# Attention phase: one-time fills of the key-stack tail and the value tile moved from the vector engine to GpSimd, with their own semaphore

A Trainium2 kernel in raw Bass, reviewed for correctness before it was run.

## The reference

~~~python
import numpy as np
import jax
import jax.numpy as jnp
def _softmax(x, axis=-1):
    return jax.nn.softmax(x, axis=axis)
def _gelu(x):
    return jax.nn.gelu(x, approximate=True)
def _silu(x):
    return jax.nn.silu(x)
def _sigmoid(x):
    return jax.nn.sigmoid(x)
def _layernorm(x, axis=-1, eps=1e-05):
    m = jnp.mean(x, axis=axis, keepdims=True)
    v = jnp.var(x, axis=axis, keepdims=True)
    return (x - m) / jnp.sqrt(v + eps)
def _scatter_add(tgt, idx, src, axis=0):
    return tgt.at[idx].add(src)
def _segment_sum(src, seg, n):
    return jax.ops.segment_sum(src, seg, n)
kernel_name = 'mk_lm_tower_d1_tok_ids1024_r4_519e41'
def setup_inputs(seed: int=0):
    np.random.seed(seed)
    _w = jnp.asarray
    def _rec_inputs():
        import jax
        import jax.numpy as jnp
        _rk = jax.random.key(seed)
        x = jax.random.randint(jax.random.fold_in(_rk, 1), (8, 1024), 0, 64, jnp.int32)
        return x
    x = _rec_inputs()
    def _L0_tok_setup():
        import jax, jax.numpy as jnp
        import numpy as np
        N_FFT = 64
        HOP = 64
        NUM_FREQ = N_FFT // 2 + 1
        def _stft_mag(sig, window):
            L = sig.shape[1]
            pad = N_FFT // 2
            x = jnp.pad(sig, ((0, 0), (pad, pad)), mode='reflect')
            n_frames = 1 + L // HOP
            idx = jnp.arange(n_frames)[:, None] * HOP + jnp.arange(N_FFT)[None, :]
            frames = x[:, idx] * window
            spec = jnp.fft.rfft(frames, axis=-1)
            r, im = (spec.real, spec.imag)
            m2 = r * r + im * im
            mag = jnp.where(m2 == 0, 0.0, jnp.sqrt(jnp.where(m2 == 0, 1.0, m2)))
            return (mag, n_frames)
        def _linear_interp_last(feat, out_len):
            in_len = feat.shape[-1]
            coord = jnp.clip((jnp.arange(out_len) + 0.5) * (in_len / out_len) - 0.5, 0.0, in_len - 1.0)
            i0 = jnp.floor(coord).astype(jnp.int32)
            i1 = jnp.minimum(i0 + 1, in_len - 1)
            w = (coord - i0).astype(feat.dtype)
            return feat[..., i0] * (1.0 - w) + feat[..., i1] * w
        key = jax.random.key(seed)
        k0, k1, k2 = jax.random.split(key, 3)
        B, L, V, d_model = (2, 256, 64, 256)
        d_emb = int(d_model * 0.7)
        d_stft = d_model - d_emb
        input_ids = jax.random.randint(k0, (B, L), 0, V)
        emb_table = jax.random.normal(k1, (V, d_emb), jnp.float32) * 0.02
        proj_w = jax.random.normal(k2, (d_stft, V * NUM_FREQ), jnp.float32) * 0.02
        proj_b = jnp.zeros((d_stft,), jnp.float32)
        n = jnp.arange(N_FFT, dtype=jnp.float32)
        window = 0.5 * (1.0 - jnp.cos(2.0 * jnp.pi * n / N_FFT))
        return {'input_ids': input_ids, 'emb_table': emb_table, 'proj_w': proj_w, 'proj_b': proj_b, 'window': window}
    _L0_tok_all = _L0_tok_setup()
    _L0_tok_in = {k: v for k, v in _L0_tok_all.items() if k in ('emb_table', 'proj_w', 'proj_b', 'window')}
    del _L0_tok_all
    def _L0_attn_setup():
        import jax, jax.numpy as jnp
        import numpy as np
        import math
        N_HEADS = 16
        ROPE_BASE = 10000.0
        def build_rope_cache(seq_len, head_dim):
            theta = ROPE_BASE ** (-jnp.arange(0, head_dim, 2, dtype=jnp.float32) / head_dim)
            seq = jnp.arange(seq_len, dtype=jnp.float32)
            freqs = jnp.einsum('i,j->ij', seq, theta)
            return (jnp.sin(freqs), jnp.cos(freqs))
        def apply_rope(x, sin, cos):
            sin = sin[None, :, None, :]
            cos = cos[None, :, None, :]
            x1, x2 = (x[..., ::2], x[..., 1::2])
            return jnp.concatenate([x1 * cos - x2 * sin, x1 * sin + x2 * cos], axis=-1)
        key = jax.random.key(seed)
        ks = jax.random.split(key, 6)
        B, T, C = (2, 512, 256)
        s = 1.0 / math.sqrt(C)
        return {'x': jax.random.normal(ks[0], (B, T, C), dtype=jnp.float32), 'Wq': jax.random.normal(ks[1], (C, C), dtype=jnp.float32) * s, 'bq': jnp.zeros((C,), dtype=jnp.float32), 'Wk': jax.random.normal(ks[2], (C, C), dtype=jnp.float32) * s, 'bk': jnp.zeros((C,), dtype=jnp.float32), 'Wv': jax.random.normal(ks[3], (C, C), dtype=jnp.float32) * s, 'bv': jnp.zeros((C,), dtype=jnp.float32), 'Wo': jax.random.normal(ks[4], (C, C), dtype=jnp.float32) * s, 'bo': jnp.zeros((C,), dtype=jnp.float32)}
    _L0_attn_all = _L0_attn_setup()
    _L0_attn_in = {k: v for k, v in _L0_attn_all.items() if k in ('Wq', 'bq', 'Wk', 'bk', 'Wv', 'bv', 'Wo', 'bo')}
    del _L0_attn_all
    def _L0_ffn_setup():
        import math
        import jax, jax.numpy as jnp
        import numpy as np
        D_MODEL = 256
        D_HIDDEN = 512
        N_EXPERTS = 8
        TOP_K = 2
        CAPACITY_FACTOR = 1.25
        def _moe_forward(x, w_router, w_gate, w_down):
            B, T, D = x.shape
            N = B * T
            xf = x.reshape(N, D)
            logits = xf.astype(jnp.float32) @ w_router.T
            gates = jax.nn.softmax(logits, axis=-1)
            topk_gates, topk_idx = jax.lax.top_k(gates, TOP_K)
            expert_mask = jax.nn.one_hot(topk_idx, N_EXPERTS, dtype=jnp.int32).sum(axis=1)
            capacity = math.ceil(N / N_EXPERTS * CAPACITY_FACTOR)
            position_in_expert = jnp.cumsum(expert_mask, axis=0) - 1
            expert_mask = expert_mask * (position_in_expert < capacity)
            keep = jnp.take_along_axis(expert_mask, topk_idx, axis=1) > 0
            topk_gates = topk_gates * keep
            topk_gates = topk_gates / (topk_gates.sum(axis=-1, keepdims=True) + 1e-06)
            hidden = jax.nn.silu(xf @ w_gate.T)
            combine = (topk_gates[:, :, None] * jax.nn.one_hot(topk_idx, N_EXPERTS, dtype=topk_gates.dtype)).sum(axis=1)
            y = jnp.zeros((N, D), dtype=x.dtype)
            for e in range(N_EXPERTS):
                y = y + combine[:, e:e + 1] * (hidden @ w_down[e].T)
            return y.reshape(B, T, D)
        key = jax.random.key(seed)
        k0, k1, k2, k3 = jax.random.split(key, 4)
        B, T = (2, 512)
        x = jax.random.normal(k0, (B, T, D_MODEL), dtype=jnp.float32)
        w_router = jax.random.normal(k1, (N_EXPERTS, D_MODEL), dtype=jnp.float32) * 0.02
        w_gate = jax.random.normal(k2, (D_HIDDEN, D_MODEL), dtype=jnp.float32) * 0.02
        w_down = jax.random.normal(k3, (N_EXPERTS, D_MODEL, D_HIDDEN), dtype=jnp.float32) * 0.02
        return {'x': x, 'w_router': w_router, 'w_gate': w_gate, 'w_down': w_down}
    _L0_ffn_all = _L0_ffn_setup()
    _L0_ffn_in = {k: v for k, v in _L0_ffn_all.items() if k in ('w_router', 'w_gate', 'w_down')}
    del _L0_ffn_all
    return {'x': x, 'L0_tok_emb_table': _L0_tok_in['emb_table'], 'L0_tok_proj_w': _L0_tok_in['proj_w'], 'L0_tok_proj_b': _L0_tok_in['proj_b'], 'L0_tok_window': _L0_tok_in['window'], 'L0_attn_Wq': _L0_attn_in['Wq'], 'L0_attn_bq': _L0_attn_in['bq'], 'L0_attn_Wk': _L0_attn_in['Wk'], 'L0_attn_bk': _L0_attn_in['bk'], 'L0_attn_Wv': _L0_attn_in['Wv'], 'L0_attn_bv': _L0_attn_in['bv'], 'L0_attn_Wo': _L0_attn_in['Wo'], 'L0_attn_bo': _L0_attn_in['bo'], 'L0_ffn_w_router': _L0_ffn_in['w_router'], 'L0_ffn_w_gate': _L0_ffn_in['w_gate'], 'L0_ffn_w_down': _L0_ffn_in['w_down']}
def reference(x, L0_tok_emb_table, L0_tok_proj_w, L0_tok_proj_b, L0_tok_window, L0_attn_Wq, L0_attn_bq, L0_attn_Wk, L0_attn_bk, L0_attn_Wv, L0_attn_bv, L0_attn_Wo, L0_attn_bo, L0_ffn_w_router, L0_ffn_w_gate, L0_ffn_w_down):
    import jax
    import jax.numpy as jnp
    def _L0_tok_ref(input_ids, emb_table, proj_w, proj_b, window):
        import jax, jax.numpy as jnp
        import numpy as np
        N_FFT = 64
        HOP = 64
        NUM_FREQ = N_FFT // 2 + 1
        def _stft_mag(sig, window):
            L = sig.shape[1]
            pad = N_FFT // 2
            x = jnp.pad(sig, ((0, 0), (pad, pad)), mode='reflect')
            n_frames = 1 + L // HOP
            idx = jnp.arange(n_frames)[:, None] * HOP + jnp.arange(N_FFT)[None, :]
            frames = x[:, idx] * window
            spec = jnp.fft.rfft(frames, axis=-1)
            r, im = (spec.real, spec.imag)
            m2 = r * r + im * im
            mag = jnp.where(m2 == 0, 0.0, jnp.sqrt(jnp.where(m2 == 0, 1.0, m2)))
            return (mag, n_frames)
        def _linear_interp_last(feat, out_len):
            in_len = feat.shape[-1]
            coord = jnp.clip((jnp.arange(out_len) + 0.5) * (in_len / out_len) - 0.5, 0.0, in_len - 1.0)
            i0 = jnp.floor(coord).astype(jnp.int32)
            i1 = jnp.minimum(i0 + 1, in_len - 1)
            w = (coord - i0).astype(feat.dtype)
            return feat[..., i0] * (1.0 - w) + feat[..., i1] * w
        B, L = input_ids.shape
        V = emb_table.shape[0]
        word_embeds = emb_table[input_ids]
        sig = jax.nn.one_hot(input_ids, V, dtype=jnp.float32)
        sig = jnp.transpose(sig, (0, 2, 1)).reshape(B * V, L)
        mag, T = _stft_mag(sig, window)
        feat = mag.reshape(B, V, T, NUM_FREQ).transpose(0, 3, 1, 2)
        feat = feat.reshape(B, NUM_FREQ * V, T)
        up = _linear_interp_last(feat, L)
        stft_feat = jnp.transpose(up, (0, 2, 1))
        stft_enc = stft_feat @ proj_w.T + proj_b
        return jnp.concatenate([word_embeds, stft_enc], axis=-1)
    def _L0_attn_ref(x, Wq, bq, Wk, bk, Wv, bv, Wo, bo):
        import jax, jax.numpy as jnp
        import numpy as np
        import math
        N_HEADS = 16
        ROPE_BASE = 10000.0
        def build_rope_cache(seq_len, head_dim):
            theta = ROPE_BASE ** (-jnp.arange(0, head_dim, 2, dtype=jnp.float32) / head_dim)
            seq = jnp.arange(seq_len, dtype=jnp.float32)
            freqs = jnp.einsum('i,j->ij', seq, theta)
            return (jnp.sin(freqs), jnp.cos(freqs))
        def apply_rope(x, sin, cos):
            sin = sin[None, :, None, :]
            cos = cos[None, :, None, :]
            x1, x2 = (x[..., ::2], x[..., 1::2])
            return jnp.concatenate([x1 * cos - x2 * sin, x1 * sin + x2 * cos], axis=-1)
        B, T, C = x.shape
        H = N_HEADS
        D = C // H
        q = (x @ Wq.T + bq).reshape(B, T, H, D)
        k = (x @ Wk.T + bk).reshape(B, T, H, D)
        v = (x @ Wv.T + bv).reshape(B, T, H, D)
        sin, cos = build_rope_cache(T, D)
        q = apply_rope(q, sin, cos)
        k = apply_rope(k, sin, cos)
        scores = jnp.einsum('bqhd,bkhd->bhqk', q, k) / math.sqrt(D)
        causal = jnp.tril(jnp.ones((T, T), dtype=bool))
        scores = jnp.where(causal[None, None], scores, -jnp.inf)
        probs = jax.nn.softmax(scores, axis=-1)
        out = jnp.einsum('bhqk,bkhd->bqhd', probs, v).reshape(B, T, C)
        return out @ Wo.T + bo
    def _L0_ffn_ref(x, w_router, w_gate, w_down):
        import math
        import jax, jax.numpy as jnp
        import numpy as np
        D_MODEL = 256
        D_HIDDEN = 512
        N_EXPERTS = 8
        TOP_K = 2
        CAPACITY_FACTOR = 1.25
        def _moe_forward(x, w_router, w_gate, w_down):
            B, T, D = x.shape
            N = B * T
            xf = x.reshape(N, D)
            logits = xf.astype(jnp.float32) @ w_router.T
            gates = jax.nn.softmax(logits, axis=-1)
            topk_gates, topk_idx = jax.lax.top_k(gates, TOP_K)
            expert_mask = jax.nn.one_hot(topk_idx, N_EXPERTS, dtype=jnp.int32).sum(axis=1)
            capacity = math.ceil(N / N_EXPERTS * CAPACITY_FACTOR)
            position_in_expert = jnp.cumsum(expert_mask, axis=0) - 1
            expert_mask = expert_mask * (position_in_expert < capacity)
            keep = jnp.take_along_axis(expert_mask, topk_idx, axis=1) > 0
            topk_gates = topk_gates * keep
            topk_gates = topk_gates / (topk_gates.sum(axis=-1, keepdims=True) + 1e-06)
            hidden = jax.nn.silu(xf @ w_gate.T)
            combine = (topk_gates[:, :, None] * jax.nn.one_hot(topk_idx, N_EXPERTS, dtype=topk_gates.dtype)).sum(axis=1)
            y = jnp.zeros((N, D), dtype=x.dtype)
            for e in range(N_EXPERTS):
                y = y + combine[:, e:e + 1] * (hidden @ w_down[e].T)
            return y.reshape(B, T, D)
        return _moe_forward(x, w_router, w_gate, w_down)
    h = _L0_tok_ref(x, L0_tok_emb_table, L0_tok_proj_w, L0_tok_proj_b, L0_tok_window)
    h = h + _L0_attn_ref(_layernorm(h, axis=-1), L0_attn_Wq, L0_attn_bq, L0_attn_Wk, L0_attn_bk, L0_attn_Wv, L0_attn_bv, L0_attn_Wo, L0_attn_bo)
    h = h + _L0_ffn_ref(_layernorm(h, axis=-1), L0_ffn_w_router, L0_ffn_w_gate, L0_ffn_w_down)
    return h
_drawn_inputs = setup_inputs
def setup_inputs(seed=0):
    import zlib
    import numpy as np
    out = dict(_drawn_inputs(seed))
    spreads = {'L0_tok_proj_b': (0.0, 0.1),
     'L0_attn_bq': (0.0, 0.39),
     'L0_attn_bk': (0.0, 0.584),
     'L0_attn_bv': (0.0, 0.1),
     'L0_attn_bo': (0.0, 0.1)}
    factors = {}
    for name, (base, spread) in spreads.items():
        noise = np.random.default_rng([zlib.crc32(name.encode()), seed]).standard_normal(out[name].shape)
        drawn = base * np.exp(spread * noise) if base else spread * noise
        out[name] = jnp.asarray(drawn.astype(out[name].dtype))
    for name, factor in factors.items():
        out[name] = (out[name] * factor).astype(out[name].dtype)
    return out
~~~

## The kernel before

This version passed the check below.

Parts that the change does not touch are left out, as marked.

~~~python
import concourse.bass as bass
from concourse import mybir
from contextlib import ExitStack
F32 = mybir.dt.float32
BF16 = mybir.dt.bfloat16
I32 = mybir.dt.int32
U32 = mybir.dt.uint32
ALU = mybir.AluOpType
ACT = mybir.ActivationFunctionType
AX = mybir.AxisListType
B, T, V, D = 8, 1024, 64, 256
P = 128
NT = T // P
NFFT, NFRAME, NFREQ = 64, 17, 33
DEMB = 179
DST = D - DEMB
BF = B * NFRAME
NH, HD, HALF = 16, 16, 8
GH, NG = 4, 4
NE, HID, CAP = 8, 512, 1280
NTOK = B * T
NTILE = NTOK // P
NSLOT = NE * CAP
SCALE = HD ** -0.5
EPS = 1e-5
STACK = 6 * HD
VW = 32
# ... lines 28 to 30 left out
HEAD_TILES = [
# ... lines 32 to 37 left out
PV_ORDER = [
# ... lines 39 to 44 left out
NSTEP = len(HEAD_TILES)
STEPS = NG * NSTEP
TILES_OF_STEP = [4, 4, 4, 4, 2]
TILES_OF_GROUP = sum(TILES_OF_STEP)
# ... lines 49 to 61 left out
MAXB = max_banks()
MAX_FROM, MAX_TILES = 3, 13
# ... lines 64 to 67 left out
POST_USES = {(2, k): [("aT", k)] for k in range(4)} | {(3, k): [("wo", k)] for k in range(4)} \
    | {(11, k): [("x2T", k)] for k in range(4)} | {(12, 0): [("logit", 0)]}
QK_ORDER = (4, 5, 0, 1, 6, 7, 2, 3)
PRE_USES = {(1, k): [("emb", k)] for k in range(4)} | {(6, k): [("xT", k)] for k in range(4)} \
    | {(7 + k // 4, k % 4): [("qk", QK_ORDER[k])] for k in range(8)} \
    | {(9, k): [("v", 2 * k), ("v", 2 * k + 1)] for k in range(2)}
ROTARY = dict(zip([(s, k) for s in range(8, 14) for k in range(TILES_OF_STEP[s % NSTEP])],
                  [1, 1, 1, 1, 1, 2, 1, 1, 1, 0, 1, 1, 1, 1, 1, 1, 1, 1, 1, 1, 0, 0]))
STORES = {(10, 1): (1, 0), (11, 0): (0, 0), (13, 0): (0, 1), (14, 0): (1, 1)}
# ... lines 77 to 108 left out
SEGMENTS = {
# ... lines 110 to 117 left out
ACT_USES = ("emb", "xT", "qk", "aT", "x2T")
NB = 3
# ... lines 120 to 142 left out
def build(nc, ins, out):
# ... lines 144 to 146 left out
    with top:
        def dram(name, shape, dt):
            return nc.dram_tensor(name, shape, dt, kind="Internal").ap()
        scratch = {
            "parts": dram("parts", [B, 2, 3, HD, NH, T], BF16),
            "h": dram("h_rows", [NTOK, D], F32),
            "h2": dram("h2", [NTOK, D], F32),
# ... lines 154 to 157 left out
        for name, shape, dt in (("zcat", [P, B, DST], F32), ("logits", [P, NTILE, NE], F32),
                                ("ident", [P, P], F32), ("b16", [P, 5, P], BF16),
                                ("iota", [P, V + 2 + NE + P], F32)):
            keep[name] = top.enter_context(nc.sbuf_tensor(name, shape, dt))
# ... lines 162 to 167 left out
def features(nc, scratch, keep, x_frames, pw, window, c_dft, c_ident, c_mask, c_iota):
    ctx = ExitStack()
    with ctx:
        def sb(name, shape, dt=F32):
            return ctx.enter_context(nc.sbuf_tensor(name, shape, dt))
        def sem(name):
            return ctx.enter_context(nc.semaphore(name))
        PER = 7
        groups = [(a, min(PER, BF - a)) for a in range(0, BF, PER)]
        W = 2 * NFREQ
# ... lines 178 to 191 left out
        bank = [ctx.enter_context(nc.psum_tensor(f"f_bank{i}", [P, 512], F32)) for i in range(2)]
        zbank = ctx.enter_context(nc.psum_tensor("zbank", [P, 512], F32))
        tbank = [ctx.enter_context(nc.psum_tensor(f"tbank{i}", [P, 512], F32)) for i in range(2)]
# ... lines 195 to 276 left out
def attention(nc, scratch, keep, x_tok, emb, pb, wq, bq, wk, bk, wv, bv, wo, bo, wr, c_interp, c_rope):
    ctx = ExitStack()
    with ctx:
        def sb(name, shape, dt=F32):
            return ctx.enter_context(nc.sbuf_tensor(name, shape, dt))
        def sem(name):
            return ctx.enter_context(nc.semaphore(name))
        def psum(name, shape):
            return ctx.enter_context(nc.psum_tensor(name, shape, F32))
        ident = keep["ident"]
        identb, mask_q, mask_k = keep["b16"][:, 0, :], keep["b16"][:, 1, :], keep["b16"][:, 2, :]
        KE = V + NFRAME + 1
        e_lhs = sb("e_lhs", [KE, T])
        ids = e_lhs[0:V, :].bitcast(I32)
        e_rhs = sb("e_rhs", [KE, D])
        iota_p = keep["iota"][:, V:V + 1]
        rope = sb("rope", [P, 2, T])
        wq_sb, wk_sb, wv_sb, wo_sb = (sb(n, [P, 2, D]) for n in ("wq_sb", "wk_sb", "wv_sb", "wo_sb"))
        wr_sb = sb("wr_sb", [P, 2, NE])
        qk_bias = sb("qk_bias", [P, 2, 2])
        bv_sb, bo_sb = sb("bv_sb", [P, D]), sb("bo_sb", [P, D])
        h = sb("h", [P, NT, D])
        hp = sb("hp", [P, NT, D])
        xn = sb("xn", [P, NT, D])
        stats = sb("stats", [P, 2, NT, 6])
        mv = sb("mv", [P, 2, NT, 2])
        var, guess, newton = (sb(n, [P, 2, NT]) for n in ("var", "guess", "newton"))
        rstd = sb("rstd", [P, 2, 2, NT])
        half_bits = sb("half_bits", [P, 2, NT], I32)
        guess_bits = sb("guess_bits", [P, 2, NT], I32)
        xnT = sb("xnT", [P, 2, T])
        qk = sb("qk", [P, 2, 2, T])
        rot = sb("rot", [P, 2, 2, T // 2])
        turned = sb("turned", [P, 2, 2, T // 2])
        parts = sb("parts_sb", [P, 2, 3, 2, T // 2], BF16)
        qs = sb("qs", [P, 2, GH, T], BF16)
        ks = sb("ks", [P, 2, GH, T], BF16)
        vals = sb("vals", [P, NT, NH, VW])
        vnext = sb("vnext", [P, NT, NH, HD])
        probs = sb("probs", [P, 2, GH, T])
        mx = sb("mx", [P, NT, GH])
        mx2 = sb("mx2", [P, NT // 2, GH])
        mparts = sb("mparts", [P, 2, GH, NT], BF16)
        mrest = sb("mrest", [P, NT, GH])
        mT = sb("mT", [2 * GH * NT, P], BF16)
        sums = sb("sums", [P, 2, 512])
        rec = sb("rec", [P, 4, GH, 1])
        attn = sb("attn", [P, NT, D])
        ring = [psum(f"ring{i}", [P, 512]) for i in range(NB)]
        st = [psum(f"st{i}", [P, T]) for i in range(2)]
        pv = psum("pv", [P, 512])
        emb_in = sem("emb_in")
        weights_in, ids_in, set_once, e_ready = sem("weights_in"), sem("ids_in"), sem("set_once"), sem("e_ready")
        ring_filled, ring_freed_act, ring_freed_dve = sem("ring_filled"), sem("ring_freed_act"), sem("ring_freed_dve")
        stats_done, aggr_done, rstd_done, normed = ([sem(f"{n}{i}") for i in range(2)] for n in
                                                    ("stats_done", "aggr_done", "rstd_done", "normed"))
        h_out, hp_in, hp_biased, h2_out, xn2_out = sem("h_out"), sem("hp_in"), sem("hp_biased"), sem("h2_out"), sem("xn2_out")
        rot_dve, rot_pool = sem("rot_dve"), sem("rot_pool")
        parts_out = [sem("q_parts_out"), sem("k_parts_out")]
        stack_in = sem("stack_in")
        st_done, exp_done, pv_done, pv_half, pv_freed = (sem("st_done"), sem("exp_done"), sem("pv_done"),
                                                         sem("pv_half"), sem("pv_freed"))
        max_joined, m_hi, m_diff, m_parts, m_rows = (
            sem("max_joined"), sem("m_hi"), sem("m_diff"), sem("m_parts"), sem("m_rows"))
        rec_done, vals_in = sem("rec_done"), sem("vals_in")
        ROT = 10
        LOADS = 6
        NTILES = NG * TILES_OF_GROUP
        N_W = 10
        block = ctx.enter_context(nc.Block())
        def wait_freed(eng, rg, use):
            act_reads, n = rg.freed(use)
            wait_for(eng, ring_freed_act if act_reads else ring_freed_dve, n)
        def take(pe, rg, use):
            n = rg.at[use]
            if n >= NB:
                wait_freed(pe, rg, rg.uses[n - NB])
            elif n == 0:
                wait_for(pe, ring_freed_act, rg.start[1])
                wait_for(pe, ring_freed_dve, rg.start[2])
            return ring[n % NB]
        def filled(eng, rg, use):
            eng.wait_ge(ring_filled, rg.filled(use))
            return ring[rg.at[use] % NB]
        def rotary(eng, ops, rg, b, i, c, buf, rot_sem, start, n):
            cols = slice(c * 512, (c + 1) * 512)
            x1, x2 = qk[:, i, 0, cols], qk[:, i, 1, cols]
            cos, sin = rope[:, 0, cols], rope[:, 1, cols]
            t1, t2, both = rot[:, buf, 0, :], rot[:, buf, 1, :], rot[:, buf]
            if n == 0:
                wait_freed(eng, rg, ("qk", 4 * i + 2 * c + 1))
# ... lines 368 to 393 left out
        DVE_ROT, FIRST_ROT = [(0, 0), (1, 1)], [(0, 0), (0, 1), (1, 1)]
# ... lines 395 to 411 left out
        def _(sp):
# ... lines 413 to 425 left out
            def stacks(b, g):
# ... lines 427 to 432 left out
                for row, term, n in ((0, 0, 3), (3, 1, 2), (5, 2, 1)):
                    for i, buf in enumerate((qs, ks)):
                        terms = (slice(0, n), slice(term, term + 1))[i]
                        src = scratch["parts"][bass.ds(b, 1), i, terms, :, g * GH:(g + 1) * GH, :]
                        src = src.rearrange("o s d h t -> (o s) d h t")
                        if i == 1:
                            src = src.to_broadcast([n, HD, GH, T])
                        sp.dma_start(buf[row * HD:(row + n) * HD, g % 2, :, :], src).then_inc(stack_in, 16)
            def shift_rows(rg, g):
                wait_freed(sp, rg, ("mT", g))
                sp.dma_start(qs[STACK:STACK + 2, g % 2, :, :], mT[:]).then_inc(m_rows, 16)
            def load_hp(b):
                wait_for(sp, h2_out, 16 * b)
# ... lines 446 to 465 left out
                shift_rows(rg, 1)
                stacks(b, 2)
                if post:
                    store_h2(rg, b - 1)
                shift_rows(rg, 2)
                stacks(b, 3)
                if post:
                    store_xn2(b - 1)
                shift_rows(rg, 3)
                if pre:
                    stacks(b + 1, 0)
                    shift_rows(rg, NG)
            rg = Ring("pro")
            load_ids(rg, 0)
            sp.dma_start(e_lhs[V:KE, :], c_interp).then_inc(emb_in, 16)
            sp.wait_ge(set_once, 1)
            sp.dma_start(e_rhs[0:V, 0:DEMB], emb).then_inc(emb_in, 16)
            sp.dma_start(e_rhs[KE - 1:KE, DEMB:D], pb).then_inc(emb_in, 16)
            for dst, src in w_rows:
                sp.dma_start(dst, src).then_inc(weights_in, 16)
            store_h(rg, 0)
            for i, c in ((0, 0), (0, 1), (1, 0), (1, 1)):
                store_parts(sp, 0, i, c)
            stacks(0, 0)
            shift_rows(rg, NG)
            body(0, Ring("first"), True, False)
            with sp.Fori(1, B - 1) as b:
                body(b, Ring("mid", b), True, True)
            body(B - 1, Ring("last", B - 1), False, True)
            load_hp(B - 1)
            store_h2(Ring("end"), B - 1)
            store_xn2(B - 1)
            sp.wait_ge(h2_out, 16 * B)
            sp.wait_ge(xn2_out, 16 * B)
            sp.wait_ge(h_out, 16 * B)
            sp.wait_ge(m_rows, 16 * NG * B)
            sp.wait_ge(stack_in, 16 * LOADS * NG * B)
        @block.gpsimd
        def _(pool):
            pool.wait_ge(weights_in, 16 * N_W)
            def copy_values(rg, b, g):
                if rg:
                    wait_freed(pool, rg, ("v", 3))
                wait_for(pool, pv_done, (b - 1) * STEPS + (g + 1) * NSTEP)
                pool.nop(nofuse=True)
                nc.gpsimd.tensor_copy(vals[:, :, g * GH:(g + 1) * GH, 0:HD],
                                      vnext[:, :, g * GH:(g + 1) * GH, :]).then_inc(vals_in, 1)
            def turn(rg, b, i, c):
                for n in range(ROT):
                    rotary(pool, nc.gpsimd, rg, b, i, c, 1, *turn_start(b, i, c), n)
            def add_bias(b):
                pool.wait_ge(hp_in, 16 * (b + 1))
                nc.gpsimd.tensor_tensor(hp[:], hp[:], bo_sb[:].unsqueeze(1).to_broadcast([P, NT, D]),
                                        ALU.add).then_inc(hp_biased, 1)
            def body(b, rg, pre, post):
                if post:
                    copy_values(None, b, 3)
                    add_bias(b - 1)
                if pre:
                    turn(rg, b + 1, 1, 0)
                    copy_values(rg, b + 1, 0)
                    turn(rg, b + 1, 0, 1)
                    for g in (1, 2):
                        copy_values(rg, b + 1, g)
            pool.wait_ge(set_once, 4)
            turn(Ring("pro"), 0, 1, 0)
            for g in range(NG):
                copy_values(Ring("pro"), 0, g)
            body(0, Ring("first"), True, False)
            with pool.Fori(1, B - 1) as b:
                body(b, Ring("mid", b), True, True)
            body(B - 1, Ring("last", B - 1), False, True)
            add_bias(B - 1)
        @block.scalar
        def _(act):
            def evac(rg, use, b):
                name, k = use
                src = filled(act, rg, use)[:]
                if name == "emb":
                    if k == 0:
                        wait_for(act, h_out, 16 * b)
                        wait_for(act, stats_done[0], NT * b)
                        wait_for(act, normed[0], NT * b)
                    nc.scalar.activation(h[:, 2 * k:2 * k + 2, :].rearrange("p t d -> p (t d)"), src,
                                         ACT.Copy).then_inc(ring_freed_act, 1)
                elif name == "qk":
                    i, c, half = k // 4, k // 2 % 2, k % 2
                    nc.scalar.activation(qk[:, i, half, c * 512:(c + 1) * 512], src, ACT.Identity,
                                         bias=qk_bias[:, i, half:half + 1]).then_inc(ring_freed_act, 1)
                else:
                    nc.scalar.activation(xnT[:, :, 256 * k:256 * (k + 1)], src.rearrange("p (c t) -> p c t", c=2),
                                         ACT.Copy).then_inc(ring_freed_act, 1)
            def exps(b, s, k, done):
                t = s % NSTEP
                act.wait_ge(st_done, b * NTILES + done + 1)
                if k == 0:
                    wait_for(act, pv_done, b * STEPS + s - 1)
                dst = probs[:, s % 2, k, :] if t < NSTEP - 1 else probs[:, s % 2, 2 * k:2 * k + 2, 0:512]
                src = st[done % 2][:] if t < NSTEP - 1 else st[done % 2][:].rearrange("p (h q) -> p h q", h=2)
                nc.scalar.activation(dst, src, ACT.Exp, scale=SCALE).then_inc(exp_done, 1)
            def copy_sums(b, g, half):
                if g < 0:
                    b, g = b - 1, NG - 1
                if half == 0:
                    act.wait_ge(pv_half, b * NG + g + 1)
                else:
                    act.wait_ge(pv_done, b * STEPS + (g + 1) * NSTEP)
                wait_for(act, rec_done, 2 * NG * b + 2 * g + half - 1)
                nc.scalar.activation(sums[:, half, :], pv[:], ACT.Copy).then_inc(pv_freed, 1)
            def body(b, rg, pre, post):
                done = 0
                for s in range(STEPS):
                    for k in range(TILES_OF_STEP[s % NSTEP]):
                        exps(b, s, k, done)
                        done += 1
                        if k == 1:
                            for g, half in copied_in(s, post):
                                copy_sums(b, g, half)
                        if pre and (s, k) in STORES:
                            store_parts(act, b + 1, *STORES[s, k])
                        for use in extra_uses(s, k, pre, post):
                            if by_act(use):
                                evac(rg, use, b + 1 if (s, k) in PRE_USES else b - 1)
            rg = Ring("pro")
            for name in ("emb", "xT"):
                for k in range(4):
                    evac(rg, (name, k), 0)
            act.wait_ge(weights_in, 16 * N_W)
            for k in QK_ORDER:
                evac(rg, ("qk", k), 0)
            body(0, Ring("first"), True, False)
            with act.Fori(1, B - 1) as b:
                body(b, Ring("mid", b), True, True)
            body(B - 1, Ring("last", B - 1), False, True)
            copy_sums(B, -1, 1)
            rg = Ring("end")
            for name in ("aT", "x2T"):
                for k in range(4):
                    evac(rg, (name, k), B - 1)
        @block.vector
        def _(dve):
            nc.vector.memset(e_rhs[:], 0.0).then_inc(set_once, 1)
            nc.vector.memset(ks[STACK:STACK + 32, :, :, :], -1.0).then_inc(set_once, 1)
            nc.vector.memset(vals[:], 0.0).then_inc(set_once, 1)
            dve.wait_ge(set_once, 3)
            nc.vector.memset(vals[:, :, :, HD:HD + 1], 1.0).then_inc(set_once, 1)
            def norm_stats(rg, b, f, tiles):
                for t in tiles:
                    wait_freed(dve, rg, (("emb", "wo")[f], t // 2))
                    nc.vector.bn_stats(stats[:, f, t, :], (h, hp)[f][:, t, :]).then_inc(stats_done[f], 1)
            def deviation(b, f):
                dve.wait_ge(stats_done[f], NT * (b + 1))
                wait_for(dve, normed[f], NT * b)
                dve.nop(nofuse=True)
                for t in range(NT):
                    nc.vector.bn_aggr(mv[:, f, t, :], stats[:, f, t, :]).then_inc(aggr_done[f], 1)
                dve.wait_ge(aggr_done[f], NT * (b + 1))
                n = 12 * b
                def step(ins):
                    ins.then_inc(rstd_done[f], 1)
                step(nc.vector.tensor_scalar(var[:, f], mv[:, f, :, 1], EPS, None, ALU.add))
                dve.wait_ge(rstd_done[f], n + 1)
                step(nc.vector.tensor_scalar(half_bits[:, f], var[:, f].bitcast(I32), 1, None, ALU.arith_shift_right))
                dve.wait_ge(rstd_done[f], n + 2)
                step(nc.vector.tensor_scalar(guess_bits[:, f], half_bits[:, f], -1.0, float(0x5F3759DF),
                                             ALU.mult, ALU.add))
                dve.wait_ge(rstd_done[f], n + 3)
                y = guess_bits[:, f].bitcast(F32)
                for r in range(3):
                    step(nc.vector.tensor_tensor(newton[:, f], y, y, ALU.mult))
                    dve.wait_ge(rstd_done[f], n + 3 * r + 4)
                    step(nc.vector.scalar_tensor_tensor(guess[:, f], newton[:, f], -0.5, var[:, f], ALU.mult, ALU.mult))
                    dve.wait_ge(rstd_done[f], n + 3 * r + 5)
                    step(nc.vector.scalar_tensor_tensor(rstd[:, f, r % 2], guess[:, f], 1.5, y, ALU.add, ALU.mult))
                    dve.wait_ge(rstd_done[f], n + 3 * r + 6)
                    y = rstd[:, f, r % 2]
            def normalise(rg, b, f, tiles):
                if tiles[0] == 0:
                    wait_for(dve, xn2_out, 16 * (b - 2 if f == 0 else b))
                    wait_for(dve, ring_filled, rg.filled(("xT", 3)) if f and ("xT", 3) in rg.at else rg.start[0])
                    dve.nop(nofuse=True)
                for t in tiles:
                    nc.vector.tensor_scalar(xn[:, t, :], (h, hp)[f][:, t, :], mv[:, f, t, 0:1], rstd[:, f, 0, t:t + 1],
                                            ALU.subtract, ALU.mult).then_inc(normed[f], 1)
            def embedding_operands(b):
# ... lines 651 to 674 left out
            def scale_half(rg, b, g, half):
# ... lines 676 to 679 left out
                wait_for(dve, ring_freed_dve, rg.start[2] + counts(rg.uses[:n])[2])
                nc.vector.reciprocal(rec[:], src[:, :, :, HD:HD + 1]).then_inc(rec_done, 1)
                dve.wait_ge(rec_done, 2 * NG * b + 2 * g + half + 1)
                dst = attn[:, 4 * half:4 * half + 4, g * GH * HD:(g + 1) * GH * HD]
                nc.vector.tensor_tensor(dst.rearrange("p t (h v) -> p t h v", h=GH), src[:, :, :, 0:HD],
                                        rec[:].to_broadcast([P, 4, GH, HD]), ALU.mult).then_inc(ring_freed_dve, 1)
            def read(rg, use, b):
                name, k = use
                bank = filled(dve, rg, use)
                if name == "v":
                    if k == 0:
                        wait_for(dve, vals_in, NG * b)
                    nc.vector.tensor_tensor(vnext[:, 2 * k:2 * k + 2], bank[:].rearrange("p (t h v) -> p t h v", t=2, h=NH),
                                            bv_sb[:].rearrange("p (h v) -> p h v", h=NH).unsqueeze(1)
                                            .to_broadcast([P, 2, NH, HD]), ALU.add).then_inc(ring_freed_dve, 1)
                elif name == "wo":
                    if k == 0:
# ... lines 697 to 727 left out
                            maxima(rg, g, m)
                        if max_turned(s, k, pre) is not None:
                            shift(rg, b, max_turned(s, k, pre))
                        for use in extra_uses(s, k, pre, post):
                            if not by_act(use):
                                read(rg, use, b + 1 if (s, k) in PRE_USES else b - 1)
                        between(rg, b, s, k, pre, post)
                    for g, half in turns_of(s, post):
                        scale_half(rg, b, g, half)
            rg = Ring("pro")
            embedding_operands(0)
            norm_stats(rg, 0, 0, range(NT))
            deviation(0, 0)
            normalise(rg, 0, 0, range(NT))
            dve.wait_ge(weights_in, 16 * N_W)
            for n in range(ROT):
                dve_rotary(dve, rg, 0, 0, n)
            for k in range(4):
                read(rg, ("v", k), 0)
            for n in range(ROT, 3 * ROT):
                dve_rotary(dve, rg, 0, n // ROT, n % ROT)
            for m in range(len(MAXB)):
                maxima(rg, NG, m)
            shift(rg, -1, NG)
            body(0, Ring("first"), True, False)
            with dve.Fori(1, B - 1) as b:
                body(b, Ring("mid", b), True, True)
            body(B - 1, Ring("last", B - 1), False, True)
            rg = Ring("end")
            scale_half(rg, B, -1, 1)
            for k in range(4):
                read(rg, ("wo", k), B - 1)
            norm_stats(rg, B - 1, 1, range(NT))
            deviation(B - 1, 1)
            normalise(rg, B - 1, 1, range(NT))
            read(rg, ("logit", 0), B - 1)
        @block.tensor
        def _(pe):
            pe.wait_ge(emb_in, 48)
            pe.wait_ge(set_once, 4)
            def turn_rows(bank, k, src):
                for c in range(2):
                    for u in range(2):
                        mm = nc.tensor.transpose(bank[:, (2 * c + u) * P:(2 * c + u + 1) * P],
                                                 src[:, 2 * k + u, c * P:(c + 1) * P], ident[:])
                return mm
            def rows_product(bank, k, w_sb):
                for u in range(2):
                    t = 2 * k + u
                    for c in range(2):
                        mm = nc.tensor.matmul(bank[:, u * D:(u + 1) * D], xnT[:, c, t * P:(t + 1) * P],
                                              w_sb[:, c, :], start=(c == 0), stop=(c == 1))
                return mm
            def extra(rg, use, b):
                name, k = use
                bank = take(pe, rg, use)
                if name == "emb":
                    if k == 0:
                        pe.wait_ge(e_ready, 2 * (b + 1))
                    for u in range(2):
                        t = 2 * k + u
                        mm = nc.tensor.matmul(bank[:, u * D:(u + 1) * D], e_lhs[:, t * P:(t + 1) * P], e_rhs[:],
                                              start=True, stop=True)
                elif name in ("xT", "x2T"):
                    pe.wait_ge(normed[0 if name == "xT" else 1], NT * b + 2 * k + 2)
                    mm = turn_rows(bank, k, xn)
                elif name == "aT":
                    if k == 0:
                        wait_freed(pe, rg, ("turn", -1, 1))
                    mm = turn_rows(bank, k, attn)
                elif name == "qk":
                    i, c, half = k // 4, k // 2 % 2, k % 2
                    if k == QK_ORDER[0]:
                        wait_freed(pe, rg, ("xT", 3))
                    for ch in range(2):
                        mm = nc.tensor.matmul(bank[:], (wq_sb, wk_sb)[i][:, ch, half * P:(half + 1) * P],
                                              xnT[:, ch, c * 512:(c + 1) * 512], start=(ch == 0), stop=(ch == 1))
                elif name == "v":
                    mm = rows_product(bank, k, wv_sb)
# ... lines 807 to 816 left out
            def max_bank(rg, b, g, m):
# ... lines 818 to 822 left out
                for n, h_ in enumerate(heads):
                    mm = nc.tensor.matmul(bank[:, n * w:(n + 1) * w], qs[0:STACK, g % 2, h_, P * i:P * (i + 1)],
                                          ks[0:STACK, g % 2, h_, k0:k0 + w], start=True, stop=(diag is None))
                    if diag is not None:
                        o = n * w + diag - k0
# ... lines 828 to 835 left out
            def score_tile(b, s, k, done):
# ... lines 837 to 841 left out
                for h_ in ([k] if t < NSTEP - 1 else [2 * k, 2 * k + 1]):
                    o = 0 if t < NSTEP - 1 else 512 * (h_ % 2)
                    for (half, j, col) in HEAD_TILES[t]:
                        q0, w = piece_range(half, j)
                        diag = j // 4 == half
                        mm = nc.tensor.matmul(tile[:, o + col:o + col + w], ks[0:STACK + 2, g % 2, h_, P * j:P * (j + 1)],
                                              qs[0:STACK + 2, g % 2, h_, q0:q0 + w], start=True, stop=not diag)
                        if diag:
                            mm = nc.tensor.matmul(tile[:, o + col:o + col + P], identb, mask_k, start=False, stop=True)
                mm.then_inc(st_done, 1)
            def sum_pieces(s, half):
                g, t = divmod(s, NSTEP)
                for (hf, j, col) in PV_ORDER[t][half]:
# ... lines 855 to 857 left out
                    for h_ in range(GH):
                        mm = nc.tensor.matmul(pv[32 * h_:32 * h_ + VW, q0:q0 + w],
                                              vals[:, j, g * GH + h_, :], probs[:, s % 2, h_, col:col + w],
                                              start=first, stop=last)
                return mm
# ... lines 863 to 882 left out
                mm.then_inc(ring_filled, 1)
            def body(b, rg, pre, post):
                done = 0
                for s in range(STEPS):
                    tiles = TILES_OF_STEP[s % NSTEP]
                    for k in range(tiles):
                        score_tile(b, s, k, done)
                        done += 1
                        g, ms = max_range(s, k, pre)
                        for m in ms[:2]:
                            max_bank(rg, b, g, m)
                        if max_turned(s, k, pre) is not None:
                            max_turn(rg, b, max_turned(s, k, pre))
                        extras = [(use, b + 1 if (s, k) in PRE_USES else b - 1) for use in extra_uses(s, k, pre, post)]
                        if tiles == 2:
                            for use, seq in extras:
                                extra(rg, use, seq)
                        if s >= 1 or post:
                            at = (b, s - 1) if s else (b - 1, STEPS - 1)
                            if k == 1:
                                sum_step(*at, 0)
                            if k == (2 if tiles > 2 else 1):
                                sum_step(*at, 1)
                        for m in ms[2:]:
                            max_bank(rg, b, g, m)
                        if tiles > 2:
                            for use, seq in extras:
                                extra(rg, use, seq)
                    for g, half in turns_of(s, post):
                        turn_half(rg, b, g, half)
            rg = Ring("pro")
            for name in ("emb", "xT"):
                for k in range(4):
                    extra(rg, (name, k), 0)
            pe.wait_ge(weights_in, 16 * N_W)
            for k in QK_ORDER:
                extra(rg, ("qk", k), 0)
            for k in range(4):
                extra(rg, ("v", k), 0)
            for m in range(len(MAXB)):
                max_bank(rg, -1, NG, m)
            max_turn(rg, -1, NG)
            body(0, Ring("first"), True, False)
            with pe.Fori(1, B - 1) as b:
                body(b, Ring("mid", b), True, True)
            body(B - 1, Ring("last", B - 1), False, True)
            rg = Ring("end")
            for part in range(2):
                sum_step(B - 1, STEPS - 1, part)
            turn_half(rg, B, -1, 1)
            for name, n in (("aT", 4), ("wo", 4), ("x2T", 4), ("logit", 1)):
                for k in range(n):
                    extra(rg, (name, k), B - 1)
def experts(nc, scratch, keep, wg, wd, out):
    ctx = ExitStack()
    with ctx:
        def sb(name, shape, dt=F32):
            return ctx.enter_context(nc.sbuf_tensor(name, shape, dt))
        def sem(name):
            return ctx.enter_context(nc.semaphore(name))
        def psum(name):
            return ctx.enter_context(nc.psum_tensor(name, [P, 512], F32))
        N = NTILE
        logits = keep["logits"]
        route = {n: sb("r_" + n, [P, N, NE]) for n in
                 ("l", "g", "t", "eq", "sel", "pre", "pos", "ex", "ex2", "first", "second", "e")}
        one = {n: sb("o_" + n, [P, N]) for n in ("mx", "sum", "rs", "n0", "v2", "need", "va", "vb", "wden")}
        slot_f = sb("slot_f", [P, N, 2])
        slot = sb("slot", [P, N, 2], I32)
        weight = sb("weight", [P, N, 2])
        selb = sb("selb", [P, N, NE], BF16)
        spare = keep["iota"][:, V + 1:V + 2]
        ecap = keep["iota"][:, V + 2:V + 2 + NE]
        NC = NSLOT // P
        TG = 8
        slot_hl = sb("slot_hl", [P, 2, N, 2], I32)
        slot_hlf = sb("slot_hlf", [P, 2, N, 2], BF16)
        rows_b = sb("rows_b", [P, P], BF16)
        place_hot = sb("place_hot", [P, 2, TG, 2, P], BF16)
# ... lines 962 to 965 left out
        NX = 8
        idx = sb("idx", [P, NX, 2], I32)
        NXS = 5
# ... lines 969 to 971 left out
        UN = 2
        NU = CAP // (UN * P)
# ... lines 974 to 1231 left out
        def _(sp):
# ... lines 1233 to 1259 left out
            for i in range(NX):
                sp.wait_ge(o_out[i], 16 * (N // NX))
        @block.gpsimd
        def _(pool):
            for gr in range(N // TG):
                hot = tile_hot[:, gr % 2]
                pool.wait_ge(tile_made, gr + 1)
                nc.gpsimd.tensor_tensor(hot[:, :, :, 2, :], hot[:, :, :, 0, :],
                                        c_rows[:, gr * TG:(gr + 1) * TG].unsqueeze(2).unsqueeze(3)
                                        .to_broadcast([P, TG, 2, NC]), ALU.mult).then_inc(tiles_made, 1)
            pool.wait_ge(route_step, marks["tokens"])
            def expert_pair(pair):
                for m in range(2 * NU):
                    n = pair * (2 * NU) + m
                    wait_for(pool, x_turned, n - NXS + 1) if m >= NXS else wait_for(pool, x_turned, pair * (2 * NU))
                    pool.nop(nofuse=True)
                    nc.gpsimd.tensor_copy(xidx[:, m % NXS, :], token[:, bass.ds(n * UN, UN)]).then_inc(idx_set, 1)
                    pool.wait_ge(idx_set, n + 1)
                    pool.nop(nofuse=True)
                    for t in range(UN):
                        nc.gpsimd.indirect_dma_start(
                            xs[:, m % NXS, t, :], None, scratch["xn2"],
                            bass.IndirectOffsetOnAxis(xidx[:, m % NXS, t:t + 1].bitcast(U32), 0)
                            ).then_inc(xs_in[m % NXS], 16)
            expert_pair(0)
            with pool.Fori(1, NE // 2) as pair:
                expert_pair(pair)
            for i in range(2):
                pool.wait_ge(y_out[i], 16 * (n_units // 2))
            def tile_group(q):
                for i in range(NX):
                    n = q * NX + i
                    wait_for(pool, ya_in[i], 32 * q)
                    pool.nop(nofuse=True)
                    nc.gpsimd.tensor_copy(idx[:, i, :], slot[:, bass.ds(n, 1), :].rearrange("p t k -> p (t k)")
                                          ).then_inc(gidx_set, 1)
                for i in range(NX):
                    n = q * NX + i
                    pool.wait_ge(gidx_set, n + 1)
                    wait_for(pool, mixed, n - NX + 1)
                    pool.nop(nofuse=True)
                    for k, dst in enumerate((ya, yb)):
                        nc.gpsimd.indirect_dma_start(
                            dst[:, i, :], None, scratch["yslot"],
                            bass.IndirectOffsetOnAxis(idx[:, i, k:k + 1].bitcast(U32), 0)).then_inc(ya_in[i], 16)
            tile_group(0)
            with pool.Fori(1, N // NX) as q:
                tile_group(q)
def constants(np):
# ... lines 1309 to 1319 left out
    interp[NFRAME] = 1
    theta = f32(10000.0) ** (-np.arange(0, HD, 2, dtype=f32) / f32(HD))
    freqs = (np.arange(T, dtype=f32)[:, None] * theta[None, :]).T.astype(np.float64)
    rope = np.stack([np.repeat(np.cos(freqs), NH, 0), np.repeat(np.sin(freqs), NH, 0)], 1).astype(f32)
# ... lines 1324 to 1334 left out
def kernel(**inputs):
# ... lines 1336 to 1358 left out
    ins = [nc.dram_tensor(k, a.shape, mybir.dt.from_np(a.dtype), kind="ExternalInput").ap() for k, a in arrays.items()]
    out = nc.dram_tensor("out", (NTOK, D), F32, kind="ExternalOutput").ap()
# ... lines 1361 to 1364 left out
~~~

## The change

The attention phase starts with constant fills: zeros in `e_rhs`, -1.0 in the rows of `ks` behind the six-term stack, zeros in `vals`, and a ones column in `vals` that yields the softmax sums. The change leaves only the `e_rhs` fill on the vector engine and gives the two larger tiles to GpSimd, which would otherwise wait for the weights. The vector engine can then begin the embedding operands sooner. A new semaphore `values_set` reports the moved fills, and TensorE waits for it only just before the first score work rather than before the first embedding matmul.

~~~diff
--- before.py
+++ after.py
@@ -324,9 +324,9 @@
         attn = sb("attn", [P, NT, D])
         ring = [psum(f"ring{i}", [P, 512]) for i in range(NB)]
         st = [psum(f"st{i}", [P, T]) for i in range(2)]
         pv = psum("pv", [P, 512])
-        emb_in = sem("emb_in")
+        emb_in, values_set = sem("emb_in"), sem("values_set")
         weights_in, ids_in, set_once, e_ready = sem("weights_in"), sem("ids_in"), sem("set_once"), sem("e_ready")
         ring_filled, ring_freed_act, ring_freed_dve = sem("ring_filled"), sem("ring_freed_act"), sem("ring_freed_dve")
         stats_done, aggr_done, rstd_done, normed = ([sem(f"{n}{i}") for i in range(2)] for n in
                                                     ("stats_done", "aggr_done", "rstd_done", "normed"))
@@ -501,8 +501,12 @@
             sp.wait_ge(m_rows, 16 * NG * B)
             sp.wait_ge(stack_in, 16 * LOADS * NG * B)
         @block.gpsimd
         def _(pool):
+            nc.gpsimd.memset(ks[STACK:STACK + 32, :, :, :], -1.0).then_inc(values_set, 1)
+            nc.gpsimd.memset(vals[:], 0.0).then_inc(values_set, 1)
+            pool.wait_ge(values_set, 2)
+            nc.gpsimd.memset(vals[:, :, :, HD:HD + 1], 1.0).then_inc(values_set, 1)
             pool.wait_ge(weights_in, 16 * N_W)
             def copy_values(rg, b, g):
                 if rg:
                     wait_freed(pool, rg, ("v", 3))
@@ -526,9 +530,9 @@
                     copy_values(rg, b + 1, 0)
                     turn(rg, b + 1, 0, 1)
                     for g in (1, 2):
                         copy_values(rg, b + 1, g)
-            pool.wait_ge(set_once, 4)
+            pool.wait_ge(values_set, 3)
             turn(Ring("pro"), 0, 1, 0)
             for g in range(NG):
                 copy_values(Ring("pro"), 0, g)
             body(0, Ring("first"), True, False)
@@ -604,12 +608,8 @@
                     evac(rg, (name, k), B - 1)
         @block.vector
         def _(dve):
             nc.vector.memset(e_rhs[:], 0.0).then_inc(set_once, 1)
-            nc.vector.memset(ks[STACK:STACK + 32, :, :, :], -1.0).then_inc(set_once, 1)
-            nc.vector.memset(vals[:], 0.0).then_inc(set_once, 1)
-            dve.wait_ge(set_once, 3)
-            nc.vector.memset(vals[:, :, :, HD:HD + 1], 1.0).then_inc(set_once, 1)
             def norm_stats(rg, b, f, tiles):
                 for t in tiles:
                     wait_freed(dve, rg, (("emb", "wo")[f], t // 2))
                     nc.vector.bn_stats(stats[:, f, t, :], (h, hp)[f][:, t, :]).then_inc(stats_done[f], 1)
@@ -763,9 +763,9 @@
             read(rg, ("logit", 0), B - 1)
         @block.tensor
         def _(pe):
             pe.wait_ge(emb_in, 48)
-            pe.wait_ge(set_once, 4)
+            pe.wait_ge(set_once, 1)
             def turn_rows(bank, k, src):
                 for c in range(2):
                     for u in range(2):
                         mm = nc.tensor.transpose(bank[:, (2 * c + u) * P:(2 * c + u + 1) * P],
@@ -918,8 +918,9 @@
             for k in QK_ORDER:
                 extra(rg, ("qk", k), 0)
             for k in range(4):
                 extra(rg, ("v", k), 0)
+            pe.wait_ge(values_set, 3)
             for m in range(len(MAXB)):
                 max_bank(rg, -1, NG, m)
             max_turn(rg, -1, NG)
             body(0, Ring("first"), True, False)
~~~

## The check

The check is the build for the chip, then a run in the instruction-level simulator with its race detector on. The run must end, and the outputs must be finite and agree with the reference within bounds. The ways it can end:

A. it passes
B. a data race: two accesses to the same memory (SBUF, PSUM or DRAM) that nothing orders, a PSUM bank conflict among them
C. a semaphore race: a wait that different increments can meet, or an increment or clear that is not ordered with a wait and can change what the wait sees
D. deadlock or hang: instructions wait on each other for ever, whether the build finds the cycle, the simulator stops, or the run times out
E. NaN or inf turns up in an output or on the way
F. wrong values: finite, but they differ from the reference by more than the check allows
G. a read of memory that was never written or still holds another tile's data, or an access out of bounds
H. the build refuses the kernel: no space, an operand or instruction that the hardware rules do not allow, or a check of the builder such as low-precision accumulation
I. the chip stops the program with an error

## The review, before the run

**`values_set` counts.** GpSimd adds 1 after the `ks` fill, 1 after the `vals` zero fill and 1 after the ones column, so the total is 3. The ones column overlaps the zero fill and is held by `pool.wait_ge(values_set, 2)`, which needs both earlier increments. The waits for 3, on GpSimd and TensorE, need all three. No loop adds to the semaphore and nothing clears it, so no wait can be met by the wrong increment.

**`set_once` counts.** The total drops from 4 to 1. The remaining visible waits are `sp.wait_ge(set_once, 1)` and `pe.wait_ge(set_once, 1)`, and both can be met. No visible wait for 3 or 4 survives.

**`ks`.** GpSimd fills partitions 96 to 127. The stack DMAs write rows 0 to 95, and `mT` goes to `qs`, so the writes are disjoint. The prologue's `max_bank` reads `ks[0:STACK]`. Only `score_tile` reads `STACK + 2` rows, and it comes after `pe.wait_ge(values_set, 3)`. Safe.

**`vals`.** `copy_values` runs after GpSimd's wait for 3. TensorE reads `vals` in `sum_pieces`, behind its own wait. Safe.

**Operands.** GpSimd memsets SBUF only, at start partitions 96 and 0, in bf16 and fp32. This touches no PSUM and allocates no new SBUF. One more semaphore on roughly forty is harmless. The fill values are unchanged, so the numerics are unchanged.

**Deadlock.** The first two fills precede every GpSimd wait and depend on nothing, and the ones column waits only for their two increments. TensorE's new wait sits after its `v` products, and GpSimd needs none of those to finish the fills.

**`e_rhs`, the place that deserves the least trust.** DVE's first instruction is `nc.vector.memset(e_rhs[:], 0.0).then_inc(set_once, 1)`, covering 82 partitions by 256 columns. The next DVE work is now `embedding_operands(0)`, whose body is not shown.

TensorE waits `pe.wait_ge(e_ready, 2 * (b + 1))`, so two operand preparations are made per sequence. One must be the one-hot in `e_lhs[0:V]`. The other must place `zcat` for that sequence in `e_rhs`, rows 64 to 80, columns 179 to 255. The visible DMAs fill only `e_rhs[0:V, 0:DEMB]` and the bias row, and no other engine's visible code writes the `zcat` part. DVE therefore very likely writes inside a region it has just memset.

Before the change, `dve.wait_ge(set_once, 3)` stood between the two writes. It was put there for `vals`, but it also covered the `e_rhs` fill. That wait has been removed, and no `dve.wait_ge(set_once, 1)` replaces it.

The natural wait in `embedding_operands` is on `ids_in`. It cannot help, because `load_ids(rg, 0)` is issued before `sp.wait_ge(set_once, 1)` and carries no order from the memset. A wait on `emb_in` reaching all 48 would help, since the later two loads follow `set_once`. The copy does not touch those bytes, though, so it has no reason to wait there.

Program order on DVE is not treated as enough in this kernel. `rec` is rewritten only after a wait for its previous DVE reader. `deviation` waits for `normed[f]` before overwriting `mv`, which DVE itself read. The old ones column waited behind the old zero fill. The Trainium skill's VectorE page likewise says that the drain between DVE instructions does not make a dependent pair safe without a semaphore.

In simulated time the memset (256 elements per partition) very probably ends before the ids arrive, so the values would be right. What is missing is the ordering edge, and the race detector looks for exactly that.

What could save it is a hidden wait on `emb_in` or `set_once`, or a detector that accepts same-engine write after write.

Chances: A 0.35, B 0.55, C 0.02, D 0.03, E 0.01, F 0.01, G 0.01, H 0.02, I 0.00.

Forecast: B.

## The result

The version failed with a data race.

~~~text
RaceCondition: Serialization hazard (Pool instruction with Q7 core 0 writing SBUF partitions 96-111 then Pool instruction with Q7 core 6 writing SBUF partitions 96-111): the earlier instruction is Pool instruction #5 and engine Pool is only synchronized with Pool instructions through #4 when the current instruction issues; two Q7 cores both reading, or both writing, the same 16 SBUF partitions at the same time can corrupt data and hang the Pool engine (seen on trn2 hardware). Make the Pool engine wait for the earlier instruction's completion before it issues the current one.
Earlier instruction:
I-819 :  PL Memset out=[dt.bfloat16@ks_set+786432:[[8192, 32], [1, 8192]]] mode=Const constant=49024  update:S[values_set]++1
Current instruction:
I-820 :  PL Memset out=[dt.float32@vals_set:[[4096, 128], [1, 4096]]] mode=Const constant=0  update:S[values_set]++1
~~~

## The repair

A later version passed the same check. Against the failing version:

~~~diff
--- before.py
+++ after.py
@@ -497,18 +497,19 @@
             store_xn2(B - 1)
             sp.wait_ge(h2_out, 16 * B)
             sp.wait_ge(xn2_out, 16 * B)
             sp.wait_ge(h_out, 16 * B)
             sp.wait_ge(m_rows, 16 * NG * B)
             sp.wait_ge(stack_in, 16 * LOADS * NG * B)
         @block.gpsimd
         def _(pool):
             nc.gpsimd.memset(ks[STACK:STACK + 32, :, :, :], -1.0).then_inc(values_set, 1)
+            pool.wait_ge(values_set, 1)
             nc.gpsimd.memset(vals[:], 0.0).then_inc(values_set, 1)
             pool.wait_ge(values_set, 2)
             nc.gpsimd.memset(vals[:, :, :, HD:HD + 1], 1.0).then_inc(values_set, 1)
             pool.wait_ge(weights_in, 16 * N_W)
             def copy_values(rg, b, g):
                 if rg:
                     wait_freed(pool, rg, ("v", 3))
                 wait_for(pool, pv_done, (b - 1) * STEPS + (g + 1) * NSTEP)
                 pool.nop(nofuse=True)
@@ -603,18 +604,19 @@
             body(B - 1, Ring("last", B - 1), False, True)
             copy_sums(B, -1, 1)
             rg = Ring("end")
             for name in ("aT", "x2T"):
                 for k in range(4):
                     evac(rg, (name, k), B - 1)
         @block.vector
         def _(dve):
             nc.vector.memset(e_rhs[:], 0.0).then_inc(set_once, 1)
+            dve.wait_ge(set_once, 1)
             def norm_stats(rg, b, f, tiles):
                 for t in tiles:
                     wait_freed(dve, rg, (("emb", "wo")[f], t // 2))
                     nc.vector.bn_stats(stats[:, f, t, :], (h, hp)[f][:, t, :]).then_inc(stats_done[f], 1)
             def deviation(b, f):
                 dve.wait_ge(stats_done[f], NT * (b + 1))
                 wait_for(dve, normed[f], NT * b)
                 dve.nop(nofuse=True)
                 for t in range(NT):
~~~

## Which parts matter

Each of these was run through the same check:

- only the part of the repair at lines 506 to 506 (from `nc.gpsimd.memset(vals[:], 0.0).then_inc(values_set, 1)`) of the failing version: failed with a data race ("RaceCondition: Single-core race (core 0) / WRITE(e_rhs) without proper synchronization with prior op WRITE(e_rhs) which is DVE instruction #54, but this WRITE is only synchronized with DVE instructions through #53. / Prior Instruction I-2161 : DVE Memset out=[dt.float32@e_rhs_set:[[256, 82], [1, 256]]] mode=Const constant=0  update:S[set_once]++1")
- only the part of the repair at lines 612 to 612 (from `def norm_stats(rg, b, f, tiles):`) of the failing version: failed with a data race, as before

## Why

The reported fault is in the two fills that now open the GpSimd block of the attention phase:

`nc.gpsimd.memset(ks[STACK:STACK + 32, :, :, :], -1.0).then_inc(values_set, 1)`
`nc.gpsimd.memset(vals[:], 0.0).then_inc(values_set, 1)`

Nothing stands between them. The first wait in the block, `pool.wait_ge(values_set, 2)`, comes after the second fill.

The two fills share no byte, since `ks` and `vals` are separate tensors. They do share partitions. `STACK` is 6 * 16 = 96, so the first fill covers partitions 96 to 127; the message prints offset 786432, which is 96 * 8192, with 32 rows. The second fill covers all 128 partitions.

The message names Q7 core 0 as the writer of partitions 96-111 in the first fill and core 6 in the second. For the fill that starts at partition 96, the checker gives the first 16 partitions to core 0. For the fill that starts at 0, partitions 96-111 are the seventh group of 16 and belong to core 6. Two different cores may then write the same 16 partitions at once.

The Trainium skill's GPSIMD page says that a core starts the next Pool instruction as soon as its own share is finished, and that consecutive Pool instructions are no barrier between cores. With no wait on the first fill, the checker therefore finds Pool synchronised only through #4 when I-820 issues, with I-819 being #5.

The third fill, the ones column, starts at partition 0 as the zero fill does and already sits behind the wait for 2.

The kernel before the change could not show this hazard in these lines, because the same fills ran on the vector engine.

The change carries a second, independent fault. Before it, `dve.wait_ge(set_once, 3)` followed the vector engine's first three fills. It had been placed before the ones column, but it also proved the `e_rhs` fill complete for all later vector work. The change deleted it with the moved lines and put nothing in its place. The run with only the GpSimd part of the repair shows the result: a `WRITE(e_rhs)` not synchronised with the prior `WRITE(e_rhs)`, the memset of 82 partitions by 256 columns. That memset is DVE instruction #54, and the later write was ordered only through #53.

The repair has two lines, and both matter.
- `pool.wait_ge(values_set, 1)` between the `ks` fill and the `vals` fill makes GpSimd wait until the first fill has completed. Only one increment precedes it, so the value 1 can mean nothing else.
- `dve.wait_ge(set_once, 1)` after the `e_rhs` fill restores the lost order.

With the first line alone the check fails on `e_rhs`. With the second alone it still fails with a data race. Together they pass. Both are waits for the earlier instruction's own completion increment, so they cure the missing order and do not merely quiet the checker. The repair leaves the counts of `values_set`, TensorE's wait for 3 and the move of TensorE's wait as they were, and the check passes, so those had no part in the failure.

Not settled: the second `e_rhs` write is not printed. The shape of `zcat` and the cure by a vector-engine wait point to the body of `embedding_operands`, which is left out. The result "as before" for the second partial run is taken to be the same Pool message, though its text is not repeated. Other cures were not run.

## On a chip

By the tool's own message the Pool pair matters on the chip: two Q7 cores writing the same 16 partitions at once can corrupt data and hang the Pool engine, which it says was seen on trn2 hardware. For `e_rhs`, the skill's VectorE page measures unsynchronised read-after-write on that engine as stale but gives no write-after-write case, so harm there is not shown.

## The review in hindsight

The letter was right, and the fault named was real: the run with only the GpSimd part of the repair fails on `e_rhs`, with two unordered writes as described, though the second writer is not printed. It was not the first failure, however.

The Pool pair was passed over twice. The `ks` paragraph rightly found the fill and the stack DMAs disjoint, but closed with "Safe" without setting the fill beside the GpSimd fill that follows it. The operand line then said "GpSimd memsets SBUF only, at start partitions 96 and 0" and moved on. The assumption left unchecked was that two Pool instructions on different tensors cannot disturb each other.

The code showed two Pool writes back to back, with overlapping partitions, different start partitions and no wait until after the second. The GPSIMD page warns that consecutive Pool instructions do not hold the cores together. It also gives partitions 96-111 to core 6 in ordinary work, so the assignment of core 0 to a fill starting at 96 came only from the message. By that page alone the same core would serve those partitions in both fills, so the overlap and the missing wait gave reason for a doubt, not a proof.

On `e_rhs`, the step that decided it was noticing that the deleted wait for 3 also covered a fill it was not written for.

## What to carry to other kernels

When work moves to GpSimd, check each pair of Pool instructions with no completion wait between them by partition range and start partition, not only by bytes: two fills of different tensors raced here because different Q7 cores served the same 16 partitions. Put a wait on the first one's completion between them. When a wait is deleted along with the instructions it guarded, list every earlier instruction whose increments it counted, because it may have been the only order for another buffer. After finding one race in a change, keep looking: this change had two, and each alone failed the check.
